# Splitting the expert accumulation of the feed-forward phase between the Vector engine and GPSIMD, with part of the GELU kept in PSUM

A Trainium2 kernel in raw Bass, reviewed for correctness before it was run.

## The reference

~~~python
import numpy as np
import jax
import jax.numpy as jnp
def _softmax(x, axis=-1):
    return jax.nn.softmax(x, axis=axis)
def _gelu(x):
    return jax.nn.gelu(x, approximate=True)
def _silu(x):
    return jax.nn.silu(x)
def _sigmoid(x):
    return jax.nn.sigmoid(x)
def _layernorm(x, axis=-1, eps=1e-05):
    m = jnp.mean(x, axis=axis, keepdims=True)
    v = jnp.var(x, axis=axis, keepdims=True)
    return (x - m) / jnp.sqrt(v + eps)
def _scatter_add(tgt, idx, src, axis=0):
    return tgt.at[idx].add(src)
def _segment_sum(src, seg, n):
    return jax.ops.segment_sum(src, seg, n)
kernel_name = 'mk_xattn_ffn_d1_seqx_r8_4cc2b4'
def setup_inputs(seed: int=0):
    np.random.seed(seed)
    _w = jnp.asarray
    def _rec_inputs():
        import jax
        import jax.numpy as jnp
        _rk = jax.random.key(seed)
        x = -0.0002928 + 1 * jax.random.normal(jax.random.fold_in(_rk, 1), (64, 128, 128), jnp.float32)
        _lenS = 128 - jax.random.randint(jax.random.fold_in(_rk, 7), (64,), 0, max(1, 128 // 4) + 1, jnp.int32)
        _lenS2 = 77 - jax.random.randint(jax.random.fold_in(_rk, 8), (64,), 0, max(1, 77 // 4) + 1, jnp.int32)
        _ctx_1024P = jax.random.normal(jax.random.fold_in(_rk, 11), (64, 16, 128), jnp.float32)
        _ctx_1024c = jax.random.dirichlet(jax.random.fold_in(_rk, 511), 0.3 * jnp.ones((16,), jnp.float32), (64, 77))
        _ctx_1024t = jnp.einsum('bsk,bkd->bsd', _ctx_1024c, _ctx_1024P)
        _ctx_1024t = _ctx_1024t * jax.lax.rsqrt(jnp.mean(jnp.square(_ctx_1024t)) + 1e-12) * 0.953939
        ctx_1024 = -1.39393e-06 + 0.999914 * (_ctx_1024t + 0.3 * jax.random.normal(jax.random.fold_in(_rk, 611), (64, 77, 128), jnp.float32))
        return (x, ctx_1024)
    x, ctx_1024 = _rec_inputs()
    def _L0_xattn_setup():
        import jax, jax.numpy as jnp
        import numpy as np
        key = jax.random.key(seed)
        ks = jax.random.split(key, 8)
        B, T, S = (32, 128, 128)
        Din, H, C = (128, 128, 128)
        s = 0.02
        return {'x': jax.random.normal(ks[0], (B, T, Din), jnp.float32), 'context': jax.random.normal(ks[1], (B, S, C), jnp.float32), 'W_ih': jax.random.normal(ks[2], (4 * H, Din + H), jnp.float32) * s, 'W_hh': jax.random.normal(ks[3], (4 * H, H), jnp.float32) * s, 'b_ih': jnp.zeros((4 * H,), jnp.float32), 'b_hh': jnp.zeros((4 * H,), jnp.float32), 'Wq': jax.random.normal(ks[4], (C, H), jnp.float32) * s, 'Wout': jax.random.normal(ks[5], (H, C + H), jnp.float32) * s, 'b_out': jnp.zeros((H,), jnp.float32)}
    _L0_xattn_all = _L0_xattn_setup()
    _L0_xattn_in = {k: v for k, v in _L0_xattn_all.items() if k in ('W_ih', 'W_hh', 'b_ih', 'b_hh', 'Wq', 'Wout', 'b_out')}
    del _L0_xattn_all
    def _L0_ffn_setup():
        import jax, jax.numpy as jnp
        import numpy as np
        NEG_INF = -1e+30
        K = 2
        key = jax.random.key(seed)
        ks = jax.random.split(key, 5)
        B, S, D, O, E = (8, 256, 128, 128, 8)
        scale = 1.0 / np.sqrt(D)
        return {'x': jax.random.normal(ks[0], (B, S, D), dtype=jnp.float32), 'gate_w': jax.random.normal(ks[1], (E, D), dtype=jnp.float32) * scale, 'gate_b': jnp.zeros((E,), dtype=jnp.float32), 'expert_w': jax.random.normal(ks[2], (E, O, D), dtype=jnp.float32) * scale, 'expert_b': jnp.zeros((E, O), dtype=jnp.float32)}
    _L0_ffn_all = _L0_ffn_setup()
    _L0_ffn_in = {k: v for k, v in _L0_ffn_all.items() if k in ('gate_w', 'gate_b', 'expert_w', 'expert_b')}
    del _L0_ffn_all
    return {'x': x, 'ctx_1024': ctx_1024, 'L0_xattn_W_ih': _L0_xattn_in['W_ih'], 'L0_xattn_W_hh': _L0_xattn_in['W_hh'], 'L0_xattn_b_ih': _L0_xattn_in['b_ih'], 'L0_xattn_b_hh': _L0_xattn_in['b_hh'], 'L0_xattn_Wq': _L0_xattn_in['Wq'], 'L0_xattn_Wout': _L0_xattn_in['Wout'], 'L0_xattn_b_out': _L0_xattn_in['b_out'], 'L0_ffn_gate_w': _L0_ffn_in['gate_w'], 'L0_ffn_gate_b': _L0_ffn_in['gate_b'], 'L0_ffn_expert_w': _L0_ffn_in['expert_w'], 'L0_ffn_expert_b': _L0_ffn_in['expert_b']}
def reference(x, ctx_1024, L0_xattn_W_ih, L0_xattn_W_hh, L0_xattn_b_ih, L0_xattn_b_hh, L0_xattn_Wq, L0_xattn_Wout, L0_xattn_b_out, L0_ffn_gate_w, L0_ffn_gate_b, L0_ffn_expert_w, L0_ffn_expert_b):
    import jax
    import jax.numpy as jnp
    def _L0_xattn_ref(x, context, W_ih, W_hh, b_ih, b_hh, Wq, Wout, b_out):
        import jax, jax.numpy as jnp
        import numpy as np
        B, T, Din = x.shape
        H = W_hh.shape[1]
        def attend(h):
            q = h @ Wq.T
            scores = jnp.einsum('bc,bsc->bs', q, context)
            alpha = jax.nn.softmax(scores, axis=-1)
            ctx = jnp.einsum('bs,bsc->bc', alpha, context)
            return jnp.tanh(jnp.concatenate([ctx, h], axis=-1) @ Wout.T + b_out)
        def step(carry, x_t):
            h, c, attn = carry
            inp = jnp.concatenate([x_t, attn], axis=-1)
            gates = inp @ W_ih.T + b_ih + h @ W_hh.T + b_hh
            i, f, g, o = jnp.split(gates, 4, axis=-1)
            c = jax.nn.sigmoid(f) * c + jax.nn.sigmoid(i) * jnp.tanh(g)
            h = jax.nn.sigmoid(o) * jnp.tanh(c)
            out = attn_out = attend(h)
            return ((h, c, attn_out), out)
        h0 = jnp.zeros((B, H), x.dtype)
        init = (h0, h0, h0)
        xs = jnp.swapaxes(x, 0, 1)
        _, outs = jax.lax.scan(step, init, xs)
        return jnp.swapaxes(outs, 0, 1)
    def _L0_ffn_ref(x, gate_w, gate_b, expert_w, expert_b):
        import jax, jax.numpy as jnp
        import numpy as np
        NEG_INF = -1e+30
        K = 2
        pooled = x.mean(axis=1)
        logits = pooled @ gate_w.T + gate_b
        topk_vals, _ = jax.lax.top_k(logits, K)
        min_topk = topk_vals[:, -1:]
        masked = jnp.where(logits < min_topk, -jnp.inf, logits)
        gates = jax.nn.softmax(masked, axis=-1)
        expert_out = jax.nn.gelu(jnp.einsum('bsd,eod->beso', x, expert_w) + expert_b[None, :, None, :], approximate=False)
        return jnp.einsum('be,beso->bso', gates, expert_out)
    x = x + _L0_xattn_ref(_layernorm(x, axis=-1), ctx_1024, L0_xattn_W_ih, L0_xattn_W_hh, L0_xattn_b_ih, L0_xattn_b_hh, L0_xattn_Wq, L0_xattn_Wout, L0_xattn_b_out)
    x = x + _L0_ffn_ref(_layernorm(x, axis=-1), L0_ffn_gate_w, L0_ffn_gate_b, L0_ffn_expert_w, L0_ffn_expert_b)
    return x
_drawn_inputs = setup_inputs
def setup_inputs(seed=0):
    import zlib
    import numpy as np
    out = dict(_drawn_inputs(seed))
    spreads = {'L0_xattn_b_ih': (0.0, 0.1),
     'L0_xattn_b_hh': (0.0, 0.1),
     'L0_xattn_b_out': (0.0, 0.1),
     'L0_ffn_gate_b': (0.0, 0.1),
     'L0_ffn_expert_b': (0.0, 0.1)}
    factors = {}
    for name, (base, spread) in spreads.items():
        noise = np.random.default_rng([zlib.crc32(name.encode()), seed]).standard_normal(out[name].shape)
        drawn = base * np.exp(spread * noise) if base else spread * noise
        out[name] = jnp.asarray(drawn.astype(out[name].dtype))
    for name, factor in factors.items():
        out[name] = (out[name] * factor).astype(out[name].dtype)
    return out
~~~

## The kernel before

This version passed the check below.

Parts that the change does not touch are left out, as marked.

~~~python
from contextlib import ExitStack
import numpy as np
import concourse.bass as bass
from concourse import mybir
ALU = mybir.AluOpType
ACT = mybir.ActivationFunctionType
AX_X = mybir.AxisListType.X
F32 = mybir.dt.float32
BF16 = mybir.dt.bfloat16
B, T, D, S, E = 64, 128, 128, 77, 8
H = D
EPS = 1e-5
G = 2
NB = B // G
U = 2
PAIRS = T // U
TURNS = U * G
Q = 3
SA = 64
SB = S - SA
SD = SA + Q * SB
PRODUCTS = ((2, 0), (1, 1), (0, 2), (1, 0), (0, 1), (0, 0))
WITH_HI = tuple(p for p in PRODUCTS if p[1] == 0)
WITHOUT_HI = tuple(p for p in PRODUCTS if p[1] > 0)
KG = 4
KSTEPS = B // KG
FG = 4
FTILES = B // FG
C_ID = 0
C_SEL = C_ID + 128
C_FOLD = C_SEL + 2 * S
C_MASK = C_FOLD + B
C_ALL = C_MASK + 5
def constants():
    c = np.zeros((128, C_ALL), np.float32)
    c[:, C_ID:C_ID + 128] = np.eye(128)
    for col in range(Q * S):
        c[col % 128, C_SEL + (col // 128) * S + col % S] = 1
    for r in range(128):
        c[r, C_FOLD + r % B] = 1.0 / T
    c[SA:, C_MASK + 0] = -1
    c[:SA, C_MASK + 1] = -1
    c[SA + SB:, C_MASK + 1] = -1
    c[:SA, C_MASK + 2] = -1
    c[SA + 2 * SB:, C_MASK + 2] = -1
    c[32:, C_MASK + 3] = -1
    c[64:, C_MASK + 4] = -1
    return c
def xattn_moe(nc, x_tbd, ctx_dup, w_gates, b_ih, b_hh, w_q, w_out, b_out,
              gate_w, gate_b, expert_w, expert_b, consts, out):
    x_tb = x_tbd.rearrange("t b d -> (t b) d")
    with ExitStack() as ctx:
        def sb(name, shape, dt):
            return ctx.enter_context(nc.sbuf_tensor(name, shape, dt))
        def sem(name):
            return ctx.enter_context(nc.semaphore(name))
        cst = sb("cst", [128, C_ALL], F32)
        ident = cst[:, C_ID:C_ID + 128]
# ... lines 59 to 64 left out
        ctxT = ctx_attn[:, :].rearrange("p (b s) -> p b s", b=B)
        attn_all = ctx_attn[:, :].rearrange("p (t b) -> p t b", t=T)
        kst = sb("kst", [128, B, 2 * 128], BF16)
        vst = sb("vst", [128, B, 2, 128], BF16)
# ... lines 69 to 80 left out
        ew = sb("ew", [128, E, 128], F32)
        eb = sb("eb", [128, E], F32)
        gw = sb("gw", [128, E], F32)
        gb = sb("gb", [B, E], F32)
# ... lines 85 to 107 left out
        at = sb("at", [128, U * B], F32)
        xa = sb("xa", [128, D], F32)
        xb = sb("xb", [128, D], F32)
        st1 = sb("st1", [128, 6], F32)
        st2 = sb("st2", [128, 6], F32)
        mv1 = sb("mv1", [128, 2], F32)
        mv2 = sb("mv2", [128, 2], F32)
        ve1 = sb("ve1", [128, 1], F32)
        ve2 = sb("ve2", [128, 1], F32)
        rs1 = sb("rs1", [128, 1], F32)
        rs2 = sb("rs2", [128, 1], F32)
        mhalf = sb("mhalf", [128, 1], F32)
        xn = sb("xn", [128, D], F32)
        xq = sb("xq", [128, Q, U * B], BF16)
        xr = sb("xr", [128, U * B], F32)
        y = sb("y", [128, D], F32)
        z = sb("z", [128, D], F32)
        zsum = sb("zsum", [128, D], F32)
        pooled = sb("pooled", [128, B], F32)
        lg = sb("lg", [B, E], F32)
        top = sb("top", [B, 8], F32)
        ntop = sb("ntop", [B, 1], F32)
        keep = sb("keep", [B, E], F32)
        ge = sb("ge", [B, E], F32)
        gk = sb("gk", [B, E], F32)
        gs = sb("gs", [B, 1], F32)
        gr = sb("gr", [B, 1], F32)
        gd = sb("gd", [B, B, E], F32)
        gates = sb("gates", [128, B, E], F32)
        gl = sb("gl", [128, 4, FG, T], F32)
        acc = sb("acc", [128, 2, FG, T], F32)
        xo = v1r
        res = sb("res", [128, 2, FG, D], F32)
        bank = [ctx.enter_context(nc.psum_tensor(f"bank{n}", [128, 512], F32)) for n in range(8)]
        ps_gates = [bank[g][:, 0:4 * NB].rearrange("p (m b) -> p m b", m=4) for g in range(G)]
        ps_val = [bank[g][:, 4 * NB:(4 + Q) * NB].rearrange("p (b q) -> p b q", q=Q) for g in range(G)]
        ps_sc = [bank[2 + g][:, 0:2 * NB * Q].rearrange("p (k b q) -> p k b q", k=2, q=Q) for g in range(G)]
        ps_row = [bank[2 + g][0:NB, 256:256 + S] for g in range(G)]
        ps_den = [bank[2 + g][0:NB, 448:449] for g in range(G)]
        ps_alT = [bank[2 + g][:, 384:384 + 2 * NB].rearrange("p (k b) -> p k b", k=2) for g in range(G)]
        ps_xT = bank[4][:, 0:128]
        ps_y = bank[5][:, 0:128]
        ps_zT = bank[6][:, 0:128]
        s_w = sem("weights_loaded")
        s_ctx = [sem(f"context_loaded{n}") for n in range(4)]
        s_ew = sem("expert_weights_loaded")
        s_ms = sem("memsets_done")
        s_pm = sem("pool_memsets_done")
        s_kc = sem("kst_cleared")
        s_ws = sem("weights_scaled")
        s_wh = sem("weights_hi")
        s_wr = sem("weights_rest")
        s_wm = sem("weights_mid")
        s_wl = sem("weights_split")
        s_b = sem("bias_chain")
        s_kvp = sem("kv_products")
        s_kvh = sem("kv_hi")
        s_kvr = sem("kv_rest")
        s_kvm = sem("kv_mid")
# ... lines 167 to 189 left out
        s_at = sem("attn_ready")
        s_tm = sem("attn_mid")
        s_ts = sem("attn_split")
        s_xa = sem("xa_loaded")
        s_x1 = sem("ln1_stats")
        s_x2 = sem("ln1_mean_var")
        s_xv = sem("ln1_var_eps")
        s_xs = sem("ln1_rstd")
        s_xn = sem("ln1_ready")
        s_xT = sem("ln1_transposed")
        s_xh = sem("x_hi")
        s_xm = sem("x_mid")
        s_xl = sem("x_split")
        s_xg = sem("x_gates_done")
        s_xb = sem("xb_loaded")
        s_yT = sem("attn_pair_transposed")
        s_y = sem("y_ready")
        s_y1 = sem("ln2_stats")
        s_y2 = sem("ln2_mean_var")
        s_yv = sem("ln2_var_eps")
        s_ys = sem("ln2_rstd")
        s_z = sem("z_ready")
        s_zs = sem("z_summed")
        s_zT = sem("z_transposed")
        s_zc = sem("z_stored")
        s_gt = sem("gating_tensor")
        s_gv = sem("gating_vector")
        s_ga = sem("gating_scalar")
        s_fp = sem("expert_products")
        s_fg = sem("expert_gelu")
        s_fq = sem("expert_added")
        s_fT = sem("tile_transposed")
        s_fr = sem("tile_result")
        s_xo = [sem(f"residual_loaded{n}") for n in range(2)]
        s_held = sem("held")
        s_out = [sem(f"tile_stored{n}") for n in range(2)]
        block = ctx.enter_context(nc.Block())
        class Counts:
            def __init__(self, eng, i):
                self.eng, self.i, self.known = eng, i, {}
            def at_least(self, s, per_pair, n):
                if isinstance(self.i, int):
                    if per_pair * self.i + n > 0:
                        self.eng.wait_ge(s, per_pair * self.i + n)
                    return
                if (per_pair, n) not in self.known:
                    self.known[per_pair, n] = self.eng.snap(self.i * per_pair + n)
                self.eng.wait_ge(s, self.known[per_pair, n])
            def hold(self):
                if not isinstance(self.i, int):
                    self.eng.sem_inc(s_held, 1)
            def turn(self, s, k):
                self.at_least(s, TURNS, k + 1)
            def step(self, s, k):
                self.at_least(s, U, k + 1)
            def pair(self, s, k, by=1):
                self.at_least(s, by, by * (k + 1))
        def run_pairs(eng, body):
            body(Counts(eng, 0), True, False)
            with eng.Fori(1, PAIRS - 1) as i:
                body(Counts(eng, i), False, False)
            body(Counts(eng, PAIRS - 1), False, True)
        def attn_out(u, g):
            return at[:, u * B + g * NB:u * B + (g + 1) * NB]
        def run_tiles(eng, body):
            body(Counts(eng, 0), True, False)
            with eng.Fori(1, FTILES // 2 - 1) as i:
# ... lines 257 to 259 left out
        def _(sp):
# ... lines 261 to 267 left out
            sp.dma_start(ew[:, :, :], expert_w).then_inc(s_ew, 16)
            sp.dma_start(eb[:, :], expert_b).then_inc(s_ew, 16)
            sp.dma_start(gw[:, :], gate_w).then_inc(s_ew, 16)
            sp.dma_start(gb[:, :], gate_b).then_inc(s_ew, 16)
            def pair_loads(c, first, last):
                i = c.i
                if not last:
                    c.pair(s_xn, 0)
                    sp.dma_start(xa[:, :], x_tb[bass.ds(i * 128 + 128, 128), :]).then_inc(s_xa, 16)
                if not first:
                    c.pair(s_y, -1)
                    sp.dma_start(xb[:, :], x_tb[bass.ds(i * 128, 128), :]).then_inc(s_xb, 16)
            run_pairs(sp, pair_loads)
            def load_x(tile, n):
                sp.dma_start(xo[:, n, :, :], x_tbd[:, bass.ds(tile * FG, FG), :]).then_inc(s_xo[n], 16)
            def store_and_reload(c, first, last):
                for n in range(2):
                    c.at_least(s_fr, 2, n + 1)
                    sp.dma_start(out[:, bass.ds(c.i * (2 * FG) + n * FG, FG), :], res[:, n, :, :])\
                        .then_inc(s_out[n], 16)
                    c.at_least(s_out[n], 16, 16)
                    if not last:
                        load_x(c.i * 2 + (n + 2), n)
            for n in range(2):
                load_x(n, n)
            run_tiles(sp, store_and_reload)
        @block.gpsimd
        def _(pool):
            pool.memset(kst[:, :, Q * S:], 0.0).then_inc(s_kc, 1)
            pool.memset(mhalf[:, :], -0.5).then_inc(s_pm, 1)
            pool.memset(zsum[:, :], 0.0).then_inc(s_zs, 1)
            def rstd(wait, mv, ve, rs, s_ve, s_rs, wait_ve, hold=lambda: None):
                wait()
                hold()
                pool.tensor_scalar(ve[:, :], mv[:, 1:2], EPS, None, ALU.add).then_inc(s_ve, 1)
                wait_ve()
                pool.tensor_tensor(rs[:, :], ve[:, :], mhalf[:, :], ALU.pow).then_inc(s_rs, 1)
            pool.wait_ge(s_pm, 1)
            rstd(lambda: pool.wait_ge(s_x2, 1), mv1, ve1, rs1, s_xv, s_xs, lambda: pool.wait_ge(s_xv, 1))
            for k in range(KSTEPS):
                pool.wait_ge(s_kvm, k + 1)
                part = kst[:, k * KG:(k + 1) * KG, :]
                pool.tensor_tensor(part[:, :, 2 * S:3 * S], kr[:, k % 2, :, :], part[:, :, S:2 * S],
                                   ALU.subtract).then_inc(s_kl, 1)
            def finish(c, k):
                rstd(lambda: c.pair(s_y2, k), mv2, ve2, rs2, s_yv, s_ys, lambda: c.pair(s_yv, k),
                     c.hold)
                c.pair(s_z, k)
                c.pair(s_zs, k)
                pool.tensor_tensor(zsum[:, :], zsum[:, :], z[:, :], ALU.add).then_inc(s_zs, 1)
            def pair_work(c, first, last):
                if not last:
                    rstd(lambda: c.pair(s_x2, 1), mv1, ve1, rs1, s_xv, s_xs, lambda: c.pair(s_xv, 1),
                         c.hold)
                if not first:
                    finish(c, -1)
            run_pairs(pool, pair_work)
            c = Counts(pool, PAIRS - 1)
            finish(c, 0)
        @block.scalar
        def _(act):
            act.dma_start(wf[:, :, :], w_gates).then_inc(s_w, 16)
            act.dma_start(bi[:, :, :], b_ih).then_inc(s_w, 16)
            act.dma_start(bh[:, :, :], b_hh).then_inc(s_w, 16)
            act.dma_start(bo[:, :], b_out).then_inc(s_w, 16)
            act.dma_start(xa[:, :], x_tb[0:128, :]).then_inc(s_xa, 16)
            for k in range(KSTEPS + 1):
                if k < KSTEPS:
                    p, rows = k % 2, slice(k * KG, (k + 1) * KG)
                    act.wait_ge(s_kvp, 3 * k + 1)
                    act.activation(kst[:, rows, 0:S], bank[p][:, 0:KG * S].rearrange("p (b s) -> p b s", b=KG),
                                   ACT.Copy, scale=0.5).then_inc(s_kvh, 1)
                    act.wait_ge(s_kvp, 3 * k + 2)
                    if k >= 2:
                        act.wait_ge(s_kvr, 3 * (k - 1))
                    act.copy(v0hi[:, p, :, :], bank[2 + p][:, :].rearrange("p (b j) -> p b j", b=KG))\
                        .then_inc(s_kvh, 1)
                    act.wait_ge(s_kvp, 3 * k + 3)
                    act.copy(v1hi[:, p, :, :], bank[4 + p][:, :].rearrange("p (b j) -> p b j", b=KG))\
                        .then_inc(s_kvh, 1)
                if k >= 1:
                    p, rows = (k - 1) % 2, slice((k - 1) * KG, k * KG)
                    act.wait_ge(s_kvr, 3 * k)
                    if k >= 3:
                        act.wait_ge(s_vl, k - 2)
                    act.copy(kst[:, rows, S:2 * S], kr[:, p, :, :])
                    act.copy(v1mid[:, p, :, :], v1r[:, p, :, :]).then_inc(s_kvm, 1)
            act.wait_ge(s_xT, 1)
            def x_hi(u):
# ... lines 357 to 360 left out
            x_hi(1)
            def gates(c, k, g):
                c.turn(s_gates, k)
                act.activation(tg[g][:, :, :], ps_gates[g], ACT.Tanh).then_inc(s_tg, 1)
                c.turn(s_c, k)
                act.activation(tc[g][:, :], c2[g][:, :], ACT.Tanh, scale=0.5).then_inc(s_tc, 1)
            def exps(c, k, g):
                c.turn(s_mx, k)
                act.activation(expo[g][:, :], ps_row[g], ACT.Exp, bias=neg_max[g][:, 0:1],
                               accum_out=ps_den[g]).then_inc(s_ex, 1)
            def attn(c, k, g, u):
                c.turn(s_vs, k)
                act.activation(atq[g][:, 0, :], at_in[g][:, :], ACT.Tanh, bias=bo[:, 0:1])
                c.pair(s_yT, -1)
                act.activation(attn_out(u, g), at_in[g][:, :], ACT.Tanh, bias=bo[:, 0:1])\
                    .then_inc(s_at, 1)
            def save_attn(c, k):
                c.turn(s_at, TURNS * (k + 1) - 1)
                i = c.i
                act.copy(attn_all[:, bass.ds((i + k) * U, U), :].rearrange("p u b -> p (u b)"), at[:, :])
            def store_z(c, k):
                c.pair(s_zT, k)
                i = c.i
                dst = zT[:, :, bass.ds((i + k) * U, U)].rearrange("p b u -> p u b")
                act.copy(dst, ps_zT.rearrange("p (u b) -> p u b", u=U)).then_inc(s_zc, 1)
            def pair_work(c, first, last):
                for u in range(U):
                    for g in range(G):
                        gates(c, u * G + g, g)
                    if u == 0 and not first:
                        save_attn(c, -1)
                    for g in range(G):
                        exps(c, u * G + g, g)
                    attn(c, u * G, 0, u)
                    if not last:
                        c.step(s_xg, u)
                        c.pair(s_xT, 1)
                        c.step(s_xl, U - 1 + u)
                        x_hi(u)
                    if u == 1 and not first:
                        store_z(c, -1)
                    for g in range(1, G):
                        attn(c, u * G + g, g, u)
            run_pairs(act, pair_work)
            save_attn(Counts(act, PAIRS - 1), 0)
            store_z(Counts(act, PAIRS - 1), 0)
            act.wait_ge(s_gv, 3)
            act.activation(ge[:, :], lg[:, :], ACT.Exp, bias=ntop[:, 0:1]).then_inc(s_ga, 1)
            def tiles(c, first, last):
                for n in range(2 * E):
                    c.at_least(s_fp, 2 * E, n + 1)
                    c.at_least(s_fq, 2 * E * FG, (n - 4 + 1) * FG)
                    act.activation(gl[:, n % 4, :, :], bank[n % 4][:, :].rearrange("p (b t) -> p b t", b=FG),
                                   ACT.Gelu, bias=eb[:, n % E:n % E + 1]).then_inc(s_fg, 1)
            run_tiles(act, tiles)
        @block.vector
        def _(dve):
            dve.memset(ones[:, :], 1.0).then_inc(s_ms, 1)
            dve.memset(onesf[:, :], 1.0)
            for g in range(G):
                dve.memset(c2[g][:, :], 0.0)
                dve.memset(hq[g][:, :, :], 0.0)
                dve.memset(atq[g][:, :, :], 0.0)
                if g < G - 1:
                    dve.memset(alpha[g][:, :], 0.0)
            dve.memset(alpha[G - 1][:, :], 0.0).then_inc(s_ms, 1)
            dve.wait_ge(s_w, 16 * 7)
            for kind, blocks, factor in ((0, (0, 1, 3), 0.5), (1, (0, 1, 3), 0.5),
                                         (2, (0, 1, 3), 0.25), (2, (2,), 0.5), (3, (0,), 0.5)):
                for m in blocks:
                    w = wf[:, 4 * kind + m, :]
                    dve.tensor_scalar(w, w, factor, None, ALU.mult).then_inc(s_ws, 1)
            dve.tensor_tensor(bi[:, :, :], bi[:, :, :], bh[:, :, :], ALU.add).then_inc(s_b, 1)
            dve.wait_ge(s_b, 1)
            for m in (0, 1, 3):
                dve.tensor_scalar(bi[:, m, :], bi[:, m, :], 0.5, None, ALU.mult).then_inc(s_b, 1)
            dve.wait_ge(s_ws, 11)
            dve.tensor_copy(w3[:, 0, :, :], wf[:, :, :]).then_inc(s_wh, 1)
            dve.wait_ge(s_b, 4)
            dve.tensor_copy(bhi[:, :, :], bi[:, :, :]).then_inc(s_b, 1)
            dve.wait_ge(s_wh, 1)
            dve.tensor_tensor(wf[:, :, :], wf[:, :, :], w3[:, 0, :, :], ALU.subtract).then_inc(s_wr, 1)
            dve.wait_ge(s_b, 5)
            dve.scalar_tensor_tensor(out=bh[:, :, :], in0=bhi[:, :, :], scalar=mask(3), in1=bi[:, :, :],
                                     op0=ALU.mult, op1=ALU.add).then_inc(s_b, 1)
            dve.wait_ge(s_wr, 1)
            dve.tensor_copy(w3[:, 1, :, :], wf[:, :, :]).then_inc(s_wm, 1)
# ... lines 448 to 452 left out
            dve.scalar_tensor_tensor(out=b3[:, :, :], in0=bhi[:, :, :], scalar=mask(4), in1=bh[:, :, :],
                                     op0=ALU.mult, op1=ALU.add).then_inc(s_wl, 1)
            def ln1_apply(wait_rstd, wait_xn_read):
                wait_rstd()
                wait_xn_read()
                dve.tensor_scalar(xn[:, :], xa[:, :], mv1[:, 0:1], rs1[:, 0:1], ALU.subtract, ALU.mult)\
                    .then_inc(s_xn, 1)
            def x_parts(c, k, u):
# ... lines 461 to 471 left out
            for k in range(KSTEPS + 1):
                if k < KSTEPS:
# ... lines 474 to 477 left out
                    dve.scalar_tensor_tensor(
                        out=kr[:, p, :, :], in0=bank[p][:, 0:KG * S].rearrange("p (b s) -> p b s", b=KG),
                        scalar=0.5, in1=kst[:, rows, 0:S], op0=ALU.mult, op1=ALU.subtract).then_inc(s_kvr, 1)
                    dve.wait_ge(s_kvh, 3 * k + 2)
                    dve.scalar_tensor_tensor(
                        out=vst[:, rows, 0, :], in0=v0hi[:, p, :, :], scalar=mask(0),
                        in1=bank[2 + p][:, :].rearrange("p (b j) -> p b j", b=KG),
                        op0=ALU.mult, op1=ALU.add).then_inc(s_kvr, 1)
                    dve.wait_ge(s_kvh, 3 * k + 3)
                    if k >= 2:
                        dve.wait_ge(s_vl, k - 1)
                    dve.scalar_tensor_tensor(
                        out=v1r[:, p, :, :], in0=v1hi[:, p, :, :], scalar=mask(1),
                        in1=bank[4 + p][:, :].rearrange("p (b j) -> p b j", b=KG),
                        op0=ALU.mult, op1=ALU.add).then_inc(s_kvr, 1)
                if k >= 1:
                    p, rows = (k - 1) % 2, slice((k - 1) * KG, k * KG)
                    dve.wait_ge(s_kvm, k)
                    dve.scalar_tensor_tensor(
                        out=vst[:, rows, 1, :], in0=v1mid[:, p, :, :], scalar=mask(2), in1=v1r[:, p, :, :],
                        op0=ALU.mult, op1=ALU.add).then_inc(s_vl, 1)
            for u in range(U):
                x_parts(Counts(dve, 0), u, u)
            def cell(c, k, g):
                t_in, t_forget, t_cell, t_out = (tg[g][:, m, :] for m in range(4))
                c.turn(s_tg, k)
                dve.scalar_tensor_tensor(out=in_term[g][:, :], in0=t_in, scalar=1.0, in1=t_cell,
                                         op0=ALU.add, op1=ALU.mult)
                dve.scalar_tensor_tensor(out=forget_term[g][:, :], in0=t_forget, scalar=1.0, in1=c2[g][:, :],
                                         op0=ALU.add, op1=ALU.mult).then_inc(s_ct, 1)
                c.turn(s_ct, k)
                dve.scalar_tensor_tensor(out=c2[g][:, :], in0=forget_term[g][:, :], scalar=0.5,
                                         in1=in_term[g][:, :], op0=ALU.mult, op1=ALU.add).then_inc(s_c, 1)
                c.turn(s_tc, k)
                dve.scalar_tensor_tensor(out=hq[g][:, 0, :], in0=t_out, scalar=1.0, in1=tc[g][:, :],
                                         op0=ALU.add, op1=ALU.mult)
                dve.scalar_tensor_tensor(out=h2[g][:, :], in0=t_out, scalar=1.0, in1=tc[g][:, :],
                                         op0=ALU.add, op1=ALU.mult).then_inc(s_h, 1)
                c.turn(s_h, k)
                dve.tensor_tensor(hr[g][:, :], h2[g][:, :], hq[g][:, 0, :], ALU.subtract)
# ... lines 518 to 520 left out
            def score_sum(c, k, g):
                c.turn(s_sp, k)
                dve.tensor_reduce(sc[g][:, :, :], ps_sc[g], AX_X, ALU.add).then_inc(s_ss, 1)
            def row_max(c, k, g):
                c.turn(s_row, k)
                dve.tensor_reduce(neg_max[g][:, :], ps_row[g], AX_X, ALU.max, negate=True).then_inc(s_mx, 1)
            def normalise(c, k, g):
                c.turn(s_ex, k)
                dve.reciprocal(rden[g][:, :], ps_den[g]).then_inc(s_rd, 1)
                c.turn(s_rd, k)
                for first, count in ((0, SA), (SA, SB)):
                    last = dve.tensor_scalar(
                        alpha[g][:, Q * first:Q * (first + count)].rearrange("p (k s) -> p k s", k=Q),
                        expo[g][:, first:first + count].unsqueeze(1).to_broadcast([NB, Q, count]),
                        rden[g][:, 0:1], None, ALU.mult)
                last.then_inc(s_al, 1)
            def alpha_parts(c, k, g):
# ... lines 538 to 546 left out
            def value_sum(c, k, g):
                c.turn(s_vp, k)
                dve.tensor_reduce(at_in[g][:, :], ps_val[g], AX_X, ALU.add).then_inc(s_vs, 1)
            def attn_parts(c, k, g, u):
                c.turn(s_at, k)
# ... lines 552 to 557 left out
            def ln2_add(c, k):
                c.pair(s_yT, k)
                c.pair(s_xb, k, 16)
                dve.tensor_tensor(y[:, :], ps_y, xb[:, :], ALU.add).then_inc(s_y, 1)
            def ln2_stats(c, k):
                c.pair(s_y, k)
# ... lines 564 to 568 left out
            def ln2_apply(c, k):
                c.pair(s_ys, k)
                dve.tensor_scalar(z[:, :], y[:, :], mv2[:, 0:1], rs2[:, 0:1], ALU.subtract, ALU.mult)\
                    .then_inc(s_z, 1)
            def pair_work(c, first, last):
                for u in range(U):
                    k0, k1 = u * G, u * G + 1
                    ln1, ln2 = (u == 0 and not last), (u == 1 and not first)
                    cell(c, k0, 0)
                    cell(c, k1, 1)
# ... lines 579 to 615 left out
            dve.wait_ge(s_gt, 1)
            dve.tensor_copy(pooled[:, :], bank[4][:, 0:B]).then_inc(s_gv, 1)
            dve.wait_ge(s_gt, 2)
            dve.wait_ge(s_ew, 64)
            dve.tensor_tensor(lg[:, :], bank[4][0:B, B:B + E], gb[:, :], ALU.add).then_inc(s_gv, 1)
            dve.wait_ge(s_gv, 2)
            dve.max(top[:, :], lg[:, :]).then_inc(s_b, 1)
            dve.wait_ge(s_b, 8)
            dve.tensor_scalar(ntop[:, :], top[:, 0:1], -1.0, None, ALU.mult).then_inc(s_gv, 1)
            dve.tensor_scalar(keep[:, :], lg[:, :], top[:, 1:2], None, ALU.is_ge).then_inc(s_b, 1)
            dve.wait_ge(s_ga, 1)
            dve.wait_ge(s_b, 9)
            dve.tensor_tensor(gk[:, :], ge[:, :], keep[:, :], ALU.mult).then_inc(s_b, 1)
            dve.wait_ge(s_b, 10)
            dve.tensor_reduce(gs[:, :], gk[:, :], AX_X, ALU.add).then_inc(s_b, 1)
            dve.wait_ge(s_b, 11)
            dve.reciprocal(gr[:, :], gs[:, :]).then_inc(s_b, 1)
            dve.wait_ge(s_b, 12)
            dve.tensor_scalar(ge[:, :], gk[:, :], gr[:, 0:1], None, ALU.mult).then_inc(s_b, 1)
            dve.wait_ge(s_b, 13)
            dve.tensor_tensor(gd[:, :, :], ge[:, :].unsqueeze(1).to_broadcast([B, B, E]),
                              cst[0:B, C_ID:C_ID + B].unsqueeze(2).to_broadcast([B, B, E]), ALU.mult)\
                .then_inc(s_gv, 1)
            dve.wait_ge(s_gt, 3)
            dve.tensor_copy(gates[:, :, :], bank[5][:, :].rearrange("p (b e) -> p b e", e=E)).then_inc(s_gv, 1)
            dve.wait_ge(s_gv, 5)
            def add_expert(c, n, e):
                c.at_least(s_fg, 2 * E, n * E + e + 1)
                if e == 0:
                    c.at_least(s_fT, 2, n - 1)
                for q in range(FG):
                    c.at_least(s_fq, 2 * E * FG, (n * E + e - 1) * FG + q + 1)
                    row = c.i * (2 * FG) + (n * FG + q)
                    before = attn_all[:, :, bass.ds(row, 1)].rearrange("p t b -> p b t") if e == 0 else acc[:, n, q:q + 1, :]
                    last = dve.scalar_tensor_tensor(
                        out=acc[:, n, q:q + 1, :], in0=gl[:, (n * E + e) % 4, q:q + 1, :],
                        scalar=gates[:, bass.ds(row, 1), e], in1=before, op0=ALU.mult, op1=ALU.add)
                    last.then_inc(s_fq, 1)
            def result(c, n, ago):
                p, back = (n - ago) % 2, (1 if ago > n else 0)
                c.at_least(s_fT, 2, n - ago + 1)
                c.at_least(s_xo[p], 16, 16 * (1 - back))
                dve.tensor_tensor(res[:, p, :, :], bank[6 + p][:, :].rearrange("p (b d) -> p b d", b=FG),
                                  xo[:, p, :, :], ALU.add).then_inc(s_fr, 1)
            def tiles(c, first, last):
                for n in range(2):
                    for e in range(E):
                        add_expert(c, n, e)
                        if e == 5 and not (first and n == 0):
                            result(c, n, 1)
                if last:
                    result(c, 1, 0)
            run_tiles(dve, tiles)
        @block.tensor
        def _(pe):
            mm = pe.matmul
            pe.wait_ge(s_w, 16 * 7)
            for k in range(KSTEPS):
                p = k % 2
                if k % (KSTEPS // 4) == 0:
                    pe.wait_ge(s_ctx[k // (KSTEPS // 4)], 16)
                def reusable(product):
                    if k >= 2:
                        pe.wait_ge(s_kvr, 3 * (k - 2) + product + 1)
                reusable(0)
                mm(bank[p][:, 0:KG * S], wq[:, :], ctxT[:, k * KG:(k + 1) * KG, 0:S], start=True, stop=True)\
                    .then_inc(s_kvp, 1)
                reusable(1)
                for q in range(KG):
                    for half in range(2):
                        last = mm(bank[2 + p][half * SA:(half + 1) * SA, q * 128:(q + 1) * 128],
                                  ctxT[:, k * KG + q, 0:SA], wo[:, :], start=True, stop=True)
                last.then_inc(s_kvp, 1)
                reusable(2)
                for q in range(KG):
                    last = mm(bank[4 + p][:, q * 128:(q + 1) * 128], ctxT[:, k * KG + q, :], wo[:, :],
                              start=True, stop=True)
                last.then_inc(s_kvp, 1)
# ... lines 694 to 758 left out
            cut = 3 * NB // 4
            def pair_work(c, first, last):
                for u in range(U):
                    last_step = last and u == U - 1
# ... lines 763 to 767 left out
                    attn_gates(c, k1, 1)
                    if u == 0 and not first:
                        pe.transpose(ps_y, at[:, :], ident).then_inc(s_yT, 1)
                    if not last_step:
# ... lines 772 to 787 left out
                    turn_alpha(c, k1, 1)
                    if u == 1 and not first:
                        c.pair(s_z, -1)
                        pe.transpose(ps_zT, z[:, :], ident).then_inc(s_zT, 1)
                    if not last_step:
                        c.step(s_xl, u + 1)
                        x_gates(0, 1 - u)
                    values(c, k0, 0, range(cut, NB))
                    values(c, k1, 1, range(NB))
            run_pairs(pe, pair_work)
            c = Counts(pe, PAIRS - 1)
            for g in range(G):
                c.turn(s_at, TURNS - G + g)
            c.pair(s_y, -1)
            pe.transpose(ps_y, at[:, :], ident).then_inc(s_yT, 1)
            c.pair(s_z, 0)
            c.pair(s_zc, -1)
            pe.transpose(ps_zT, z[:, :], ident).then_inc(s_zT, 1)
            pe.wait_ge(s_zs, PAIRS + 1)
            pe.wait_ge(s_ew, 64)
            mm(bank[4][:, 0:B], zsum[:, :], fold, start=True, stop=True).then_inc(s_gt, 1)
            pe.wait_ge(s_gv, 1)
            mm(bank[4][0:B, B:B + E], pooled[:, :], gw[:, :], start=True, stop=True).then_inc(s_gt, 1)
            pe.wait_ge(s_gv, 4)
            mm(bank[5][:, :], onesf[:, :], gd[:, :, :].rearrange("p b e -> p (b e)"), start=True, stop=True)\
                .then_inc(s_gt, 1)
            pe.wait_ge(s_zc, PAIRS)
            def tile_back(c, n, ago):
                p = (n - ago) % 2
                c.at_least(s_fq, 2 * E * FG, (n - ago + 1) * E * FG)
                for q in range(FG):
                    last = pe.transpose(bank[6 + p][:, q * 128:(q + 1) * 128], acc[:, p, q, :], ident)
                last.then_inc(s_fT, 1)
            def tiles(c, first, last):
                for n in range(2):
                    for e in range(E):
                        k = n * E + e
                        c.at_least(s_fg, 2 * E, k - 4 + 1)
                        pe.matmul(bank[k % 4][:, :], ew[:, e, :],
                                  zT[:, bass.ds(c.i * (2 * FG) + n * FG, FG), :].rearrange("p b t -> p (b t)"),
                                  start=True, stop=True).then_inc(s_fp, 1)
                        if e == 4 and not (first and n == 0):
                            tile_back(c, n, 1)
                if last:
                    tile_back(c, 1, 0)
            run_tiles(pe, tiles)
def kernel(x, ctx_1024, L0_xattn_W_ih, L0_xattn_W_hh, L0_xattn_b_ih, L0_xattn_b_hh, L0_xattn_Wq,
           L0_xattn_Wout, L0_xattn_b_out, L0_ffn_gate_w, L0_ffn_gate_b, L0_ffn_expert_w, L0_ffn_expert_b):
    import concourse.bacc as bacc
    from concourse.bass_utils import run_bass_kernel_spmd as run
    x, context = np.asarray(x), np.asarray(ctx_1024)
    w_ih, w_hh, w_out = (np.asarray(a) for a in (L0_xattn_W_ih, L0_xattn_W_hh, L0_xattn_Wout))
    c_t = context.transpose(2, 0, 1)
    ctx_dup = np.zeros((D, B, 128), np.float32)
    ctx_dup[:, :, :S] = c_t
    for k in (1, 2):
        ctx_dup[:, :, SA + k * SB:SA + (k + 1) * SB] = c_t[:, :, SA:]
    w_gates = np.concatenate([w_ih[:, :D].T, w_ih[:, D:].T, w_hh.T, w_out[:, D:].T], axis=1)
    def bias_rows(b):
        rows = np.zeros((128, 4 * 128), np.float32)
        rows[[0, 32, 64]] = np.asarray(b)
        return rows.reshape(128, 4, 128)
    arrays = {
        "x_tbd": x.transpose(1, 0, 2),
        "ctx_dup": ctx_dup,
        "w_gates": w_gates.reshape(128, 13, 128),
        "b_ih": bias_rows(L0_xattn_b_ih),
# ... lines 855 to 866 left out
    ins = {k: nc.dram_tensor(f"in_{k}", v.shape, mybir.dt.from_np(v.dtype), kind="ExternalInput").ap()
           for k, v in arrays.items()}
    out = nc.dram_tensor("out", (T, B, D), F32, kind="ExternalOutput").ap()
# ... lines 870 to 873 left out
~~~

## The change

In the expert phase the Vector engine did all four gated multiply-adds for each expert of a tile. The change gives one of the four batch rows to GPSIMD, which multiplies the GELU result by the gate and then adds it into its own slice of `acc`. ScalarE writes that row's GELU to a small SBUF ring `gl`, and writes the other three rows' GELU back in place into their PSUM bank, where the Vector engine reads it. The single accumulate semaphore is replaced by separate counts for the two accumulating engines, so both can run in parallel.

~~~diff
--- before.py
+++ after.py
@@ -25,8 +25,9 @@
 KG = 4
 KSTEPS = B // KG
 FG = 4
 FTILES = B // FG
+FV = FG - 1
 C_ID = 0
 C_SEL = C_ID + 128
 C_FOLD = C_SEL + 2 * S
 C_MASK = C_FOLD + B
@@ -133,9 +134,10 @@
         gs = sb("gs", [B, 1], F32)
         gr = sb("gr", [B, 1], F32)
         gd = sb("gd", [B, B, E], F32)
         gates = sb("gates", [128, B, E], F32)
-        gl = sb("gl", [128, 4, FG, T], F32)
+        gl = sb("gl", [128, 4, T], F32)
+        gated = sb("gated", [128, 2, T], F32)
         acc = sb("acc", [128, 2, FG, T], F32)
         xo = v1r
         res = sb("res", [128, 2, FG, D], F32)
         bank = [ctx.enter_context(nc.psum_tensor(f"bank{n}", [128, 512], F32)) for n in range(8)]
@@ -215,10 +217,13 @@
         s_gt = sem("gating_tensor")
         s_gv = sem("gating_vector")
         s_ga = sem("gating_scalar")
         s_fp = sem("expert_products")
-        s_fg = sem("expert_gelu")
-        s_fq = sem("expert_added")
+        s_fg = sem("expert_gelu_vector")
+        s_fh = sem("expert_gelu_pool")
+        s_fv = sem("expert_added_vector")
+        s_fm = sem("expert_gated_pool")
+        s_fx = sem("expert_added_pool")
         s_fT = sem("tile_transposed")
         s_fr = sem("tile_result")
         s_xo = [sem(f"residual_loaded{n}") for n in range(2)]
         s_held = sem("held")
@@ -323,8 +328,29 @@
                     finish(c, -1)
             run_pairs(pool, pair_work)
             c = Counts(pool, PAIRS - 1)
             finish(c, 0)
+            pool.wait_ge(s_gv, 5)
+            def add_expert(c, n, e):
+                k = n * E + e
+                row = c.i * (2 * FG) + (n * FG + FV)
+                c.at_least(s_fh, 2 * E, k + 1)
+                c.at_least(s_fx, 2 * E, k - 2 + 1)
+                pool.tensor_tensor(gated[:, e % 2, :], gl[:, k % 4, :],
+                                   gates[:, bass.ds(row, 1), e].to_broadcast([128, T]), ALU.mult)\
+                    .then_inc(s_fm, 1)
+                if e == 0:
+                    c.at_least(s_fT, 2, n - 1)
+                c.at_least(s_fm, 2 * E, k + 1)
+                c.at_least(s_fx, 2 * E, k)
+                before = attn_all[:, :, bass.ds(row, 1)].rearrange("p t b -> p (t b)") if e == 0 \
+                    else acc[:, n, FV, :]
+                pool.tensor_tensor(acc[:, n, FV, :], gated[:, e % 2, :], before, ALU.add).then_inc(s_fx, 1)
+            def tiles(c, first, last):
+                for n in range(2):
+                    for e in range(E):
+                        add_expert(c, n, e)
+            run_tiles(pool, tiles)
         @block.scalar
         def _(act):
             act.dma_start(wf[:, :, :], w_gates).then_inc(s_w, 16)
             act.dma_start(bi[:, :, :], b_ih).then_inc(s_w, 16)
@@ -408,11 +434,13 @@
             act.activation(ge[:, :], lg[:, :], ACT.Exp, bias=ntop[:, 0:1]).then_inc(s_ga, 1)
             def tiles(c, first, last):
                 for n in range(2 * E):
                     c.at_least(s_fp, 2 * E, n + 1)
-                    c.at_least(s_fq, 2 * E * FG, (n - 4 + 1) * FG)
-                    act.activation(gl[:, n % 4, :, :], bank[n % 4][:, :].rearrange("p (b t) -> p b t", b=FG),
-                                   ACT.Gelu, bias=eb[:, n % E:n % E + 1]).then_inc(s_fg, 1)
+                    for_vector, for_pool = bank[n % 4][:, 0:FV * T], bank[n % 4][:, FV * T:]
+                    c.at_least(s_fm, 2 * E, n - 4 + 1)
+                    act.activation(gl[:, n % 4, :], for_pool, ACT.Gelu, bias=eb[:, n % E:n % E + 1])\
+                        .then_inc(s_fh, 1)
+                    act.activation(for_vector, for_vector, ACT.Gelu, bias=eb[:, n % E:n % E + 1]).then_inc(s_fg, 1)
             run_tiles(act, tiles)
         @block.vector
         def _(dve):
             dve.memset(ones[:, :], 1.0).then_inc(s_ms, 1)
@@ -642,16 +670,19 @@
             def add_expert(c, n, e):
                 c.at_least(s_fg, 2 * E, n * E + e + 1)
                 if e == 0:
                     c.at_least(s_fT, 2, n - 1)
-                for q in range(FG):
-                    c.at_least(s_fq, 2 * E * FG, (n * E + e - 1) * FG + q + 1)
+                for j in range(FV):
+                    c.at_least(s_fv, 2 * E * FV, (n * E + e - 1) * FV + j + 1)
+                    q = j
                     row = c.i * (2 * FG) + (n * FG + q)
-                    before = attn_all[:, :, bass.ds(row, 1)].rearrange("p t b -> p b t") if e == 0 else acc[:, n, q:q + 1, :]
-                    last = dve.scalar_tensor_tensor(
-                        out=acc[:, n, q:q + 1, :], in0=gl[:, (n * E + e) % 4, q:q + 1, :],
-                        scalar=gates[:, bass.ds(row, 1), e], in1=before, op0=ALU.mult, op1=ALU.add)
-                    last.then_inc(s_fq, 1)
+                    before = attn_all[:, :, bass.ds(row, 1)].rearrange("p t b -> p b t") if e == 0 \
+                        else acc[:, n, q:q + 1, :]
+                    dve.scalar_tensor_tensor(
+                        out=acc[:, n, q:q + 1, :],
+                        in0=bank[(n * E + e) % 4][:, q * T:(q + 1) * T].unsqueeze(1),
+                        scalar=gates[:, bass.ds(row, 1), e], in1=before, op0=ALU.mult, op1=ALU.add)\
+                        .then_inc(s_fv, 1)
             def result(c, n, ago):
                 p, back = (n - ago) % 2, (1 if ago > n else 0)
                 c.at_least(s_fT, 2, n - ago + 1)
                 c.at_least(s_xo[p], 16, 16 * (1 - back))
@@ -813,17 +844,18 @@
                 .then_inc(s_gt, 1)
             pe.wait_ge(s_zc, PAIRS)
             def tile_back(c, n, ago):
                 p = (n - ago) % 2
-                c.at_least(s_fq, 2 * E * FG, (n - ago + 1) * E * FG)
+                c.at_least(s_fv, 2 * E * FV, (n - ago + 1) * E * FV)
+                c.at_least(s_fx, 2 * E, (n - ago + 1) * E)
                 for q in range(FG):
                     last = pe.transpose(bank[6 + p][:, q * 128:(q + 1) * 128], acc[:, p, q, :], ident)
                 last.then_inc(s_fT, 1)
             def tiles(c, first, last):
                 for n in range(2):
                     for e in range(E):
                         k = n * E + e
-                        c.at_least(s_fg, 2 * E, k - 4 + 1)
+                        c.at_least(s_fv, 2 * E * FV, (k - 4 + 1) * FV)
                         pe.matmul(bank[k % 4][:, :], ew[:, e, :],
                                   zT[:, bass.ds(c.i * (2 * FG) + n * FG, FG), :].rearrange("p b t -> p (b t)"),
                                   start=True, stop=True).then_inc(s_fp, 1)
                         if e == 4 and not (first and n == 0):
~~~

## The check

The check is the build for the chip, then a run in the instruction-level simulator with its race detector on. The run must end, and the outputs must be finite and agree with the reference within bounds. The ways it can end:

A. it passes
B. a data race: two accesses to the same memory (SBUF, PSUM or DRAM) that nothing orders, a PSUM bank conflict among them
C. a semaphore race: a wait that different increments can meet, or an increment or clear that is not ordered with a wait and can change what the wait sees
D. deadlock or hang: instructions wait on each other for ever, whether the build finds the cycle, the simulator stops, or the run times out
E. NaN or inf turns up in an output or on the way
F. wrong values: finite, but they differ from the reference by more than the check allows
G. a read of memory that was never written or still holds another tile's data, or an access out of bounds
H. the build refuses the kernel: no space, an operand or instruction that the hardware rules do not allow, or a check of the builder such as low-precision accumulation
I. the chip stops the program with an error

## The review, before the run

The change is confined to the tile phase: 8 trips of 2 tiles by 8 experts, with `k` from 0 to 15 in each trip.

**PSUM banks 0–3, the largest change in ownership.**
- PE writes `bank[k % 4]`. ScalarE reads columns 384–511, then rewrites columns 0–383 in place. The Vector engine then reads those three rows.
- ScalarE starts after `s_fp` reaches 16i+k+1, and the Vector engine starts after `s_fg` reaches 16i+k+1.
- PE reuses the bank after `c.at_least(s_fv, 2 * E * FV, (k - 4 + 1) * FV)`. At k=4 of trip 0 that is 3, meaning all three Vector reads of k=0 are done.
- ScalarE's `for_pool` read has no direct edge to PE. It precedes the `for_vector` activation on the same engine, whose `s_fg` the Vector engine waited for. The kernel already relies on this in-order completion: `act.copy(kst[...])` is covered by the next copy's `s_kvm`.
- ScalarE and the Vector engine cannot meet in one bank. ScalarE at n needs PE at n, which needs the Vector engine past n−4. Sixteen uses per trip keep the mod-4 rotation aligned over the back edge.
- The first use of the banks after the pair phase is still guarded by PE's waits on `s_gv` and `s_zc`.
- Each matmul is `start=True` over all 512 columns, so ScalarE's PSUM writes leave nothing to accumulate onto. They are fp32, so the PSUM write-dtype rule holds.

**`gl` ring.** ScalarE overwrites slot n%4 after `s_fm` reaches 16i+n−3, when GPSIMD's multiply of n−4 is finished. GPSIMD reads after `s_fh` reaches 16i+k+1.

**`gated`.** Slot e%2 equals k%2 because E is even. It is overwritten after `s_fx` reaches 16i+k−1, when the add of k−2 is done. The add waits for `s_fm` at k+1, so GPSIMD's own read-after-write is covered.

**`acc`.**
- The Vector engine owns rows 0–2 and GPSIMD owns row 3.
- Each chains on its own earlier add. The Vector wait is `(n * E + e - 1) * FV + j + 1` with 48 per trip, and GPSIMD waits for `s_fx` at k with 16 per trip.
- `tile_back` waits for both: 24 and 8 for the first tile of a trip, 48 and 16 for the last.
- Reuse waits for `s_fT` at 2i+n−1, the transpose of the tile two before, on both engines.

**Banks 6 and 7.** `result` of tile t−2 precedes the Vector adds of tile t, and PE waits for those through `s_fv`. This is as safe as before.

**Other inputs.** `gates` is the fifth `s_gv` increment, which GPSIMD waits for. `attn_all` is written by ScalarE before any `s_fh` increment. The largest row is 7·8+7=63, within B=64.

**Deadlock.** GPSIMD depends on ScalarE. ScalarE depends on PE and on GPSIMD four experts back. PE depends on the Vector engine four experts back, and on both adders only for a finished tile. At n=1, e=4 PE has already issued k=8 to 12 while waiting for k=7. No cycle appears.

**Semaphores.** Each new semaphore is incremented by one engine only and never cleared. The highest value is 8·48=384. No use of `s_fq` remains.

**Rules and space.** GPSIMD touches only SBUF. The Vector instruction has one PSUM tensor input. `gl` shrinks from 8 KiB to 2 KiB per partition and `gated` adds 1 KiB.

**Numerics.** A separate multiply and add in fp32 replaces the combined instruction, so at most the rounding differs.

**Least trusted.** Two access patterns on GPSIMD have no exact precedent here.
- `attn_all[:, :, bass.ds(row, 1)].rearrange("p t b -> p (t b)")` merges a stride-64 dimension with a size-1 dimension. It is a valid pattern if the builder ignores the unit dimension.
- `gates[...].to_broadcast([128, T])` broadcasts a slice with a run-time offset.

GPSIMD's pair loop also uses `c.hold()` and its tile loop does not. The tile loops on ScalarE, Vector and PE never used it either, and GPSIMD's body has 32 `tensor_tensor` instructions per trip.

Chances: A 84%, B 4%, C 1%, D 2%, E 1%, F 2%, G 1%, H 4%, I 1%.

Forecast: A

## The result

The version passed the check.

## An earlier try

An earlier version of this change failed with a data race:

~~~text
PsumBankConflict: PSUM bank conflict (core 0): DVE READ(bank0) and the earlier Activation READ(bank0) both use PSUM bank 0, partitions 0-31, and nothing orders them: the earlier instruction is Activation instruction #1624 and engine DVE is only synchronized with Activation instructions through #1623. Two engines may not access one 2048-byte PSUM bank within the same 32-partition quadrant at the same time, reads included and whether or not their bytes overlap (here partitions 0-127 on Activation and 0-127 on DVE): the bank is one single-ported RAM per partition and the hardware does not arbitrate. On trn2 the NEFF runs to completion and NRT reports TRAINIUM_NC_ERROR_TYPE_PSUM_COLLISION (NRT_EXEC_COMPLETED_WITH_ERR, code 1004), a colliding read can return corrupted data and a colliding Activation or DVE write is mostly dropped; measured for every pairing of a PE write, an Activation read or write and a DVE read or write in one block, clean across quadrants and across banks. Order the two with a semaphore wait, or put them on different banks. (neuron-cc's scheduler fences such pairs, in a pass concourse does not run; Tile serializes the accesses to each PSUM bank.)
[cut]
~~~

From that version to this one:

~~~diff
--- before.py
+++ after.py
@@ -430,22 +430,22 @@
             run_pairs(act, pair_work)
             save_attn(Counts(act, PAIRS - 1), 0)
             store_z(Counts(act, PAIRS - 1), 0)
             act.wait_ge(s_gv, 3)
             act.activation(ge[:, :], lg[:, :], ACT.Exp, bias=ntop[:, 0:1]).then_inc(s_ga, 1)
             def tiles(c, first, last):
                 for n in range(2 * E):
                     c.at_least(s_fp, 2 * E, n + 1)
                     for_vector, for_pool = bank[n % 4][:, 0:FV * T], bank[n % 4][:, FV * T:]
-                    act.activation(for_vector, for_vector, ACT.Gelu, bias=eb[:, n % E:n % E + 1]).then_inc(s_fg, 1)
                     c.at_least(s_fm, 2 * E, n - 4 + 1)
                     act.activation(gl[:, n % 4, :], for_pool, ACT.Gelu, bias=eb[:, n % E:n % E + 1])\
                         .then_inc(s_fh, 1)
+                    act.activation(for_vector, for_vector, ACT.Gelu, bias=eb[:, n % E:n % E + 1]).then_inc(s_fg, 1)
             run_tiles(act, tiles)
         @block.vector
         def _(dve):
             dve.memset(ones[:, :], 1.0).then_inc(s_ms, 1)
             dve.memset(onesf[:, :], 1.0)
             for g in range(G):
                 dve.memset(c2[g][:, :], 0.0)
                 dve.memset(hq[g][:, :, :], 0.0)
                 dve.memset(atq[g][:, :, :], 0.0)
@@ -849,19 +849,18 @@
                 c.at_least(s_fx, 2 * E, (n - ago + 1) * E)
                 for q in range(FG):
                     last = pe.transpose(bank[6 + p][:, q * 128:(q + 1) * 128], acc[:, p, q, :], ident)
                 last.then_inc(s_fT, 1)
             def tiles(c, first, last):
                 for n in range(2):
                     for e in range(E):
                         k = n * E + e
                         c.at_least(s_fv, 2 * E * FV, (k - 4 + 1) * FV)
-                        c.at_least(s_fh, 2 * E, k - 4 + 1)
                         pe.matmul(bank[k % 4][:, :], ew[:, e, :],
                                   zT[:, bass.ds(c.i * (2 * FG) + n * FG, FG), :].rearrange("p b t -> p (b t)"),
                                   start=True, stop=True).then_inc(s_fp, 1)
                         if e == 4 and not (first and n == 0):
                             tile_back(c, n, 1)
                 if last:
                     tile_back(c, 1, 0)
             run_tiles(pe, tiles)
 def kernel(x, ctx_1024, L0_xattn_W_ih, L0_xattn_W_hh, L0_xattn_b_ih, L0_xattn_b_hh, L0_xattn_Wq,
~~~

## Why

**The order of the two ScalarE activations.** In the version before, the Vector engine read GELU results from `gl` in SBUF, so in the tile phase it never touched banks 0–3. Now it reads columns 0–383 of `bank[k % 4]`, while ScalarE reads columns 384–511 of that bank for GPSIMD. The columns are disjoint, but the Trainium skill's page "PSUM — Partial Sum Buffer" says that two engines collide per bank and 32-partition quadrant, reads against reads included.

Of ScalarE's two counts, the Vector engine waits only for `s_fg`. In this version the `for_pool` activation, with `s_fh`, stands first, and `act.activation(for_vector, for_vector, ...).then_inc(s_fg, 1)` stands second. ScalarE runs in order, so `s_fg` covers both activations, and the bank is free of ScalarE when the Vector engine starts.

**The earlier try decides this.** There `for_vector` came first and raised `s_fg`. The read for GPSIMD followed and was not covered by that `s_fg`; its own count is `s_fh`, for which the Vector engine does not wait. The tool reported "DVE READ(bank0) and the earlier Activation READ(bank0)", with the Vector engine synchronised "through #1623" and the conflicting read being #1624. That matches an `s_fg` that covers `for_vector` and not the activation after it, although the message names no source line.

PE did wait for `s_fh` in that version. The wait protected PE's overwrite of the bank but not the Vector engine's read. Exchanging the two activations closed the conflict.

**PE's reuse of a bank.** The old wait on `s_fg` meant that ScalarE had emptied the bank. Now the bank holds live GELU values until the Vector engine has read all three rows. PE therefore waits on `c.at_least(s_fv, 2 * E * FV, (k - 4 + 1) * FV)`, which at k=4 of trip 0 is 3. Keeping `s_fg`, or losing the factor `FV`, would let the matmul overwrite rows not yet read; not run.

With the new order the `s_fh` wait in PE could go. The Vector reads follow `s_fg`, and `s_fg` follows the `for_pool` read.

**`gl` and `gated`.** ScalarE rewrites a `gl` slot after `s_fm` shows the multiply of expert n−4 finished. GPSIMD rewrites a `gated` slot after `s_fx` shows the add of k−2 finished. `E` is even, so `e % 2` equals `k % 2` across tiles. Without the `s_fm` wait a `gl` slot could change while still being read; not run. The `s_fx` wait before the multiply of k repeats a count that GPSIMD has already waited for before its add of k−1, so it is a second guard.

**`acc`.** The Vector engine owns rows 0–2 and GPSIMD owns row 3. `tile_back` transposes all four, so it needs both `s_fv` at `(n - ago + 1) * E * FV` and `s_fx` at `(n - ago + 1) * E`. Both adders wait for `s_fT` at `n - 1` before restarting a slot. Without the `s_fx` wait, nothing would order the last adds into row 3 against its transpose; not run.

**No cycle of waits.** By k=12 PE's matmul has already waited for `s_fv` of k=8. At the next `tile_back` in code order only `s_fx` of k=7 can still hold it. GPSIMD reaches that add from GELU results of experts whose matmuls PE issued earlier.

**Access patterns.** The pass shows that the builder accepts the merged `attn_all` slice and the run-time-offset `to_broadcast` on GPSIMD, and that the outputs computed through them agree within the bounds.

**Not settled.** The two versions differ in two places at once, the activation order and PE's `s_fh` wait. No run separates them. That the wait is not needed under the new order follows from that order and the clean pass.

## On a chip

The pass leaves open the time gained or lost by giving GPSIMD a two-instruction elementwise path, since nothing shown here ran on a chip. The bank handover also rests on `s_fg` of the second activation covering the first. The Trainium skill's PSUM page supports this by calling ScalarE's queue strict FIFO, and the simulator accepted it.

## The review in hindsight

The forecast was right. The deciding step was that the `for_pool` read "precedes the `for_vector` activation on the same engine, whose `s_fg` the Vector engine waited for". That is the order which the earlier try had reversed.

One link was left implicit. The review used this step to cover PE's overwrite. It then closed the ScalarE–Vector question with "ScalarE at n needs PE at n, which needs the Vector engine past n−4", which covers only ScalarE's next use of a bank against the Vector engine's reads of n−4. The opposite direction, the Vector engine reading expert n while ScalarE still reads expert n's other columns, depends on the order of the two activations. The first two bullets state that order and the wait for `s_fg`, but the review did not name them as the reason for this direction.

It also placed least trust in two GPSIMD access patterns, which the builder accepted. The order of the two activations was the more fragile place.

## What to carry to other kernels

When two instructions of one engine use parts of one PSUM bank and a second engine takes the bank over, put the increment that releases the bank on the last of the two in program order. Disjoint columns do not help, and neither does a pair of reads: the unit is bank by 32-partition quadrant. A wait added for one consumer does not protect another that is not itself ordered behind it, so check each engine that enters the bank against the last access of the engine that leaves it.
